# A change to a kernel

A Trainium2 kernel in Tile. Each change is traced through the code before it is run; then its result is given, and at the end why.

## The inputs

The reference program's inputs, by name, type and shape:

~~~text
x: float32 [4, 512, 256]
ctx_768: float32 [4, 64, 192]
L0_xattn_Wq: float32 [256, 256]
L0_xattn_bq: float32 [256]
L0_xattn_Wk: float32 [192, 256]
L0_xattn_bk: float32 [256]
L0_xattn_Wv: float32 [192, 256]
L0_xattn_bv: float32 [256]
L0_xattn_Wo: float32 [256, 256]
L0_xattn_bo: float32 [256]
L0_xattn_ln_g: float32 [256]
L0_xattn_ln_b: float32 [256]
L0_xattn_W1: float32 [256, 1024]
L0_xattn_b1: float32 [1024]
L0_xattn_W2: float32 [1024, 256]
L0_xattn_b2: float32 [256]
L1_xattn_Wq1: float32 [256, 1024]
L1_xattn_Wk1: float32 [256, 1024]
L1_xattn_Wv1: float32 [256, 1024]
L1_xattn_Wo1: float32 [1024, 256]
L1_xattn_bo1: float32 [256]
L1_xattn_Wq2: float32 [256, 1024]
L1_xattn_Wk2: float32 [192, 1024]
L1_xattn_Wv2: float32 [192, 1024]
L1_xattn_Wo2: float32 [1024, 256]
L1_xattn_bo2: float32 [256]
L1_xattn_Wp: float32 [256, 2048]
L1_xattn_bp: float32 [2048]
L1_xattn_Wf: float32 [1024, 256]
L1_xattn_bf: float32 [256]
L1_xattn_g1: float32 [256]
L1_xattn_b1: float32 [256]
L1_xattn_g2: float32 [256]
L1_xattn_b2: float32 [256]
L1_xattn_g3: float32 [256]
L1_xattn_b3: float32 [256]
L2_xattn_pre_w1: float32 [192, 256]
L2_xattn_pre_w2: float32 [256, 256]
L2_xattn_norm_w: float32 [4, 256]
L2_xattn_in_proj_w: float32 [4, 1024, 256]
L2_xattn_conv_w: float32 [4, 512, 4]
L2_xattn_conv_b: float32 [4, 512]
L2_xattn_x_proj_w: float32 [4, 48, 512]
L2_xattn_dt_proj_w: float32 [4, 512, 16]
L2_xattn_dt_proj_b: float32 [4, 512]
L2_xattn_A_log: float32 [4, 512, 16]
L2_xattn_D_param: float32 [4, 512]
L2_xattn_out_proj_w: float32 [4, 256, 512]
L2_xattn_final_norm_w: float32 [256]
L3_xattn_ln1_g: float32 [256]
L3_xattn_ln1_b: float32 [256]
L3_xattn_ln2_g: float32 [256]
L3_xattn_ln2_b: float32 [256]
L3_xattn_ln3_g: float32 [256]
L3_xattn_ln3_b: float32 [256]
L3_xattn_sa_wq: float32 [256, 256]
L3_xattn_sa_bq: float32 [256]
L3_xattn_sa_wk: float32 [256, 256]
L3_xattn_sa_bk: float32 [256]
L3_xattn_sa_wv: float32 [256, 256]
L3_xattn_sa_bv: float32 [256]
L3_xattn_sa_wo: float32 [256, 256]
L3_xattn_sa_bo: float32 [256]
L3_xattn_ca_wq: float32 [256, 256]
L3_xattn_ca_bq: float32 [256]
L3_xattn_ca_wk: float32 [256, 192]
L3_xattn_ca_bk: float32 [256]
L3_xattn_ca_wv: float32 [256, 192]
L3_xattn_ca_bv: float32 [256]
L3_xattn_ca_wo: float32 [256, 256]
L3_xattn_ca_bo: float32 [256]
L3_xattn_mlp_w1: float32 [1024, 256]
L3_xattn_mlp_b1: float32 [1024]
L3_xattn_mlp_w2: float32 [256, 1024]
L3_xattn_mlp_b2: float32 [256]
~~~

## The kernel

This version passes the check below. Parts that the changes do not touch are left out, as marked.

~~~python
from contextlib import ExitStack
import concourse.bass as bass
import concourse.tile as tile
from concourse import mybir
from concourse.masks import make_identity
from concourse._compat import with_exitstack
F32 = mybir.dt.float32
AF = mybir.ActivationFunctionType
ALU = mybir.AluOpType
AX = mybir.AxisListType
PSUM = bass.MemoryType.PSUM
DRAM = bass.MemoryType.DRAM
P = 128
# ... lines 14 to 16 left out
TPB = T // P
# ... lines 18 to 25 left out
EC = E // P
# ... lines 27 to 29 left out
PT = B * S
# ... lines 31 to 48 left out
class Pieces:
# ... lines 50 to 54 left out
    def evict(self, norms=1):
        for ev, ps in self.pend:
            ev(ps)
        self.pend.clear()
        for _ in range(norms):
            if self.norms and next(self.norms[0], 0) == 0:
                self.norms.pop(0)
# ... lines 62 to 68 left out
    def work_aside(self, n=1):
        for _ in range(min(n, len(self.aside))):
            mm, ev = self.aside.pop(0)
            tag, bufs = self.place
            self.pend.append((ev, mm(self.psum.tile([P, T], F32, name="ps_side", tag=tag, bufs=bufs))))
    def work(self, n=1, fill=1):
        for _ in range(n):
            queues = self.queues if fill else self.queues[:2]
            q = next((q for q in queues if q and (q[0][2] is None or q[0][2]())), None)
            if q is None:
                return
            fill -= q is self.fill
            mm, ev, _ = q.pop(0)
            self.pend.append((ev, mm()))
# ... lines 83 to 90 left out
    def empty(self):
        return not (any(self.queues) or self.norms or self.pend or self.aside)
# ... lines 93 to 95 left out
def kernel_body(ctx: ExitStack, tc: tile.TileContext, t: dict, out: bass.AP):
# ... lines 97 to 105 left out
    mean_w, mhalf = const[:, 0:1], const[:, 1:]
    nc.gpsimd.memset(mean_w, 1.0 / D)
    nc.gpsimd.memset(mhalf, -0.5)
    def col(name, i=0, n=1):
        at = _COL[name][0] + i
# ... lines 111 to 115 left out
    def load_w(pool, name, shape, p=P, src=None, **kw):
        w = pool.tile(shape, F32, name=f"w_{name}", **kw)
        nc.sync.dma_start(out=w, in_=(t[name] if src is None else src).rearrange("(c p) n -> p c n", p=p))
        return w
    turn = [0]
    def affine(dst, src, mul=None, add=None):
        turn[0] += 1
        if turn[0] % 2:
            if mul is None and add is None:
                nc.vector.tensor_copy(dst, src)
            elif mul is None:
                nc.vector.tensor_scalar(dst, src, add, None, ALU.add)
            elif add is None:
# ... lines 129 to 131 left out
        else:
            nc.scalar.activation(
                dst, src, AF.Identity, scale=1.0 if mul is None else mul, bias=0.0 if add is None else add
# ... lines 135 to 145 left out
    def ln_stats(pool, src, b):
# ... lines 147 to 151 left out
        rstd = pool.tile([P, TPB], F32, name="ln_rstd", tag="ln_rstd", bufs=2)
        nc.vector.tensor_scalar(rstd, mv[:, :, 1], EPS, None, ALU.add)
        nc.gpsimd.tensor_tensor(rstd, rstd, mhalf, ALU.pow)
        return mv, rstd
    def transposed(pool, psum, src, name, g=None, bb=None):
        dst = pool.tile([P, DC, T], F32, name=name, tag=name, bufs=2)
        for c in range(DC):
# ... lines 159 to 161 left out
            affine(dst[:, c, :], ps, None if g is None else col(g, c), None if bb is None else col(bb, c))
        return dst
    def ln_T(pool, psum, src, stats, b, g, bb):
        mv, rstd = stats
        xn = pool.tile([P, TPB, D], F32, name="xn", tag="xn")
        for j in range(TPB):
            i = b * TPB + j
            nc.vector.tensor_scalar(
                xn[:, j, :], src[:, i, :], mv[:, j, 0:1], rstd[:, j : j + 1], ALU.subtract, ALU.mult
# ... lines 171 to 176 left out
    def cross_kv(pool, psum, Wk, Wv, hd, bk=None, bv=None):
# ... lines 178 to 203 left out
        for b in range(B):
# ... lines 205 to 213 left out
            for r in range(2):
                q = slice(r * 64, (r + 1) * 64)
                if bv is None:
# ... lines 217 to 221 left out
    def cross_group(pool, psum, qT, j0, b, Kbd, Vbd, hd, Wo, add, dst):
# ... lines 223 to 225 left out
        for jj in range(2):
# ... lines 227 to 245 left out
            nc.vector.reciprocal(rs, rs)
# ... lines 247 to 270 left out
    def prefix_pass(pool, tmp, dram, store, A, far, h63, tail, to):
        xi, zs, dt, dtx = (store[:, i * 4 * PT : (i + 1) * 4 * PT].rearrange("p (m t) -> p m t", m=EC) for i in range(4))
        def by_pe(*pairs):
            done = []
            def on(mm, ev):
# ... lines 276 to 278 left out
                def ev_on(ps):
                    ev(ps)
                    done.append(1)
                return mm_on, ev_on
            to().aside.extend(on(mm, ev) for mm, ev in pairs)
            while len(done) < len(pairs):
# ... lines 285 to 316 left out
        for l in range(L):
# ... lines 318 to 326 left out
            rstd = pool.tile([P, 2], F32, name="prstd", tag="prstd")
            def scale(ps):
                nc.vector.tensor_scalar(rstd, ps[:, :2], EPS, None, ALU.add)
                nc.gpsimd.tensor_tensor(rstd, rstd, mhalf[:, :2], ALU.pow)
# ... lines 331 to 339 left out
            yield from by_pe(
                (
                    lambda ps: [
                        nc.tensor.matmul(
                            ps[:, k * P : (k + 1) * P],
                            rstd[:, k : k + 1].broadcast_to([P, P]),
# ... lines 346 to 359 left out
            def projected(z, m0):
# ... lines 361 to 366 left out
                def inputs(ps):
                    if z:
                        nc.scalar.copy(zs[:, m0 : m0 + 2, :].rearrange("p m t -> p (m t)"), ps)
# ... lines 370 to 373 left out
            for m0 in (0, 2):
                yield from by_pe(projected(0, m0))
                for i, xp in enumerate(xps):
                    m = m0 + i
                    to_x = xi[:, m, :].rearrange("p (b s) -> p b s", b=B)
# ... lines 379 to 393 left out
            for x in (xi, zs) if more else (xi,):
# ... lines 395 to 398 left out
            yield from by_pe(
                (
                    lambda ps: matmul_k(ps[:NX, :PT], [(w_xp[:, m, :], xi[:, m, :]) for m in range(EC)]),
# ... lines 402 to 431 left out
            nc.gpsimd.tensor_mul(dtx.rearrange("p m t -> p (m t)"), dtf, xi.rearrange("p m t -> p (m t)"))
# ... lines 433 to 442 left out
            def product(i):
                m = i // (NS // 2)
                hbs[i] = hb = tmp().tile([P, 2, PT], F32, name="phb", tag="phb", bufs=4)
                nc.gpsimd.tensor_mul(hb, dtx[:, m, :].unsqueeze(1).broadcast_to([P, 2, PT]), maps.pop((i, 0)))
# ... lines 447 to 451 left out
            def scan(i):
                dA, hb = (x.rearrange("p s t -> p (s t)") for x in (dAs.pop(i), hbs[i]))
                nc.vector.tensor_tensor_scan(hb, dA, hb, 0.0, ALU.mult, ALU.add)
            def behind(i):
                m, q = divmod(i, NS // 2)
                hb = hbs.pop(i)
# ... lines 458 to 463 left out
                bC = maps.pop((i, 1))
                if q == 0:
                    ys[m] = pool.tile([P, 2, PT], F32, name="py", tag="py", bufs=1)
# ... lines 467 to 473 left out
            def gated(m):
                y, z = ys.pop(m), zs[:, m, :]
                nc.gpsimd.tensor_scalar(y[:, 1, :], xi[:, m, :], col("l2_D", l * EC + m), None, ALU.mult)
# ... lines 477 to 500 left out
            if more:
                for _ in range(3):
                    yield
                yield from by_pe(
                    (
                        lambda ps: [
                            matmul_k(
                                ps[:, c * PT : (c + 1) * PT],
                                [(w_out[:, m, c * P : (c + 1) * P], zs[:, m, :]) for m in range(EC)],
# ... lines 510 to 517 left out
    def norm(pool, src, b, xns, bias=None, key=None, tag="xn", lag=1):
        mv = pool.tile([P, TPB, 2], F32, name="ln_mv", tag="ln_mv", bufs=3)
        rstd = pool.tile([P, TPB], F32, name="ln_rstd", tag="ln_rstd", bufs=3)
# ... lines 521 to 525 left out
        nc.vector.tensor_scalar(rstd, mv[:, :, 1], EPS, None, ALU.add)
        nc.gpsimd.tensor_tensor(rstd, rstd, mhalf, ALU.pow)
        for _ in range(lag):
            yield
        xn = src if tag is None else pool.tile([P, TPB, D], F32, name=tag, tag=tag)
        for j in range(TPB):
            i = b * TPB + j
            nc.vector.tensor_scalar(
                xn[:, j, :], src[:, i, :], mv[:, j, 0:1], rstd[:, j : j + 1], ALU.subtract, ALU.mult
            )
            if bias is not None:
                add_bias(src, bias, i)
            if j == TPB - 1:
                xns[b if key is None else key] = xn
            yield
    def features(pool, psum, xns, hTs, b, c, ln, tag="hT"):
# ... lines 542 to 548 left out
        def ev(ps):
            if ln is None:
# ... lines 551 to 558 left out
    def cross_stage(X, pool, psum, Kbd, Vbd, Wq, bq, Wo, W1, b1, W2, ln_q, ln_f, bias_q, bias_f, store=None, side=None, g_tiles=None):
# ... lines 560 to 563 left out
        at = {"wo": 0, "ff": 0}
# ... lines 565 to 575 left out
        def queries(b):
            if ln_q is None:
                xns[b] = X[:, b * TPB : (b + 1) * TPB, :]
            todo.prep.extend(features(pool, psum, xns, hTs, b, c, ln_q) for c in range(DC))
            todo.prep.extend(project(b, c) for c in range(DC))
        def out(g, jj):
# ... lines 582 to 587 left out
            def ev(ps):
                if ln_q is None:
# ... lines 590 to 598 left out
                if j == TPB - 1:
                    if ln_q is None:
                        xb, n0 = outs[b], 0
                        todo.norms.append(norm(pool, xb, 0, xf, key=b, tag=None))
                    else:
                        todo.norms.append(norm(pool, X, b, xf, bias_f, tag="xf"))
                    todo.prep.extend(features(pool, psum, xf, hF, b, c, ln_f, "hF") for c in range(DC))
            return mm, ev, lambda: g in ATs
        def half(b):
            todo.until(lambda: (b, 1) in hF and at["ff"] == b)
            if g_tiles is None:
# ... lines 610 to 621 left out
            todo.fill.extend(second(b, j) for j in range(TPB))
        def second(b, j):
# ... lines 624 to 628 left out
            def ev(ps):
                nc.vector.tensor_add(X[:, i, :], ps[:, :D], X[:, i, :])
                at["ff"] = b + (j == TPB - 1)
                if store is not None:
# ... lines 633 to 653 left out
        def divided(i):
# ... lines 655 to 657 left out
            nc.vector.reciprocal(rs, rs)
            for h in (slice(0, H // 2), slice(H // 2, H)):
                nc.gpsimd.tensor_mul(pr[:, h], pr[:, h], rs[:, h].unsqueeze(2).broadcast_to([P, H // 2, S]))
        def transposes(i):
# ... lines 662 to 664 left out
            prf = prs.pop(i).rearrange("p h s -> p (h s)")
# ... lines 666 to 671 left out
        def through_values(g):
            b = 2 * g // TPB
            po = psum.tile([P, 2, 2 * P], F32, name="ps_o", tag="po", bufs=1)
            pT = pTs.pop(g)
# ... lines 676 to 687 left out
            todo.front.extend(out(g, jj) for jj in range(2))
        with tc.manual_schedule():
            if ln_q is not None:
# ... lines 691 to 693 left out
            for i in range(NT + 3):
                b, j = divmod(i, TPB)
                if i < NT and j == 0:
                    if b >= 2:
                        half(b - 2)
                    if b < B - 1:
                        if ln_q is not None:
                            todo.norms.append(norm(pool, X, b + 1, xns, bias_q))
# ... lines 702 to 719 left out
            while todo.aside or todo.pend:
                todo.work_aside()
                todo.evict(0)
            assert todo.empty()
    def self_stage(X, pool, psum, wide, project, values, Wo, ln, bias, at_end=None, side=None):
# ... lines 725 to 737 left out
        at = {"chunk": -1, "pv": 0, "wo": 0}
# ... lines 739 to 774 left out
        def begin(n):
            b, g = divmod(n, G)
            if g == 0:
                prep.extend(features(pool, psum, xns, hTs, b, c, ln) for c in range(DC))
            prep.extend(projected(n, 0, k) for k in range(2))
            prep.extend(value(n, j) for j in range(TPB))
            prep.extend(projected(n, m, k) for m in range(1, 4) for k in range(2))
# ... lines 782 to 798 left out
        def softmaxed(k):
# ... lines 800 to 803 left out
            for h in range(2):
                ps = nms.pop((k, h))
# ... lines 806 to 813 left out
        def transposes(k, h):
            c, r = divmod(k, spc)
            hc = 2 * c + combos(k)[0][0] // 2
            for x in range(2 * h, 2 * h + 2):
# ... lines 818 to 820 left out
                pr = prs.pop((k, x))
# ... lines 822 to 830 left out
        def through_values(n_c):
            for _ in range(min(n_c, len(pv))):
                hc, t4 = pv.pop(0)
# ... lines 834 to 847 left out
                if t4 == TPB - 1:
                    for j in range(hpc):
                        pTs.pop((hc, j))
                    if half == 1:
                        finish(c)
        def finish(c):
# ... lines 854 to 858 left out
            rs = sums.pop(c)
# ... lines 860 to 875 left out
            if m == 3:
                at["pv"] = n + 1
                front.extend(projected_out(n, j) for j in range(TPB))
        with tc.manual_schedule():
# ... lines 880 to 884 left out
            for k in range(K + 4):
                n, r = divmod(k, SPG)
                if k < K and r == 0:
                    if n < NG - 1:
                        begin(n + 1)
                    elif at_end:
                        prep.append((lambda: None, lambda ps: at_end(), None))
                    if n % G == 0 and n // G < B - 1:
                        norms.append(norm(pool, X, n // G + 1, xns, bias, lag=6 if side else 1))
# ... lines 894 to 901 left out
                if back and k % spc == 0:
                    rs = sums[k // spc - 1]
                    nc.vector.reciprocal(rs, rs)
# ... lines 905 to 922 left out
                if back and (wide or (k - 1) % 2 == 1):
                    c, r1 = divmod(k - 1, spc)
                    hc = 2 * c + combos(k - 1)[0][0] // 2
                    pv.extend((hc, t4) for t4 in range(TPB))
            until(lambda: at["wo"] == NG)
            while todo.side or todo.aside or todo.pend:
# ... lines 929 to 931 left out
            assert todo.empty() and not pv
    def project_T(psum, dst, W, hT, scale=None, bias=None, m0=0):
        for m in range(0, dst.shape[1], 2):
# ... lines 935 to 938 left out
            if bias is None:
                affine(dst[:, m : m + 2, :], ps, scale)
            else:
                for k in range(2):
                    b_col = col(bias, m0 + m + k)
                    if scale is None:
# ... lines 945 to 975 left out
    def layer1(X, wp, w, ws, side, res):
        with ExitStack() as st:
# ... lines 978 to 980 left out
            def project(ps, k, m, hT, to=None):
                if hT is not None:
# ... lines 983 to 986 left out
            def values(ps, n, j, hT, V=None):
                g = n % 2
                if hT is not None:
# ... lines 990 to 1034 left out
    def gated_stage(X, pool, pn, psum, w, xns, bias, side, hT):
# ... lines 1036 to 1060 left out
        with tc.manual_schedule():
            todo.prep.extend(features(pool, psum, xns, hTs, 0, c, ("l1_g3", "l1_b3"), "hT0") for c in range(DC))
            for b in range(B):
                todo.until(lambda: (b, 1) in hTs)
                if b < B - 1:
                    todo.norms.append(norm(pn, X, b + 1, xns, bias))
                    todo.prep.extend(
# ... lines 1068 to 1079 left out
                    todo.work(1)
                    nc.vector.scalar_tensor_tensor(gT[:, f, :], ps[:, 0, :], col("l1_bp", f), ge, ALU.add, ALU.mult)
                    todo.evict(3)
                    if f in (1, 3, 5) and b < B - 1:
                        side.last(pool, 4)
                if b == B - 2:
                    side.last(pool, 40)
                todo.fill.extend(second(b, j) for j in range(TPB))
                if b >= B - 2:
                    for b1 in range(B - 1) if b == B - 2 else (b,):
                        todo.fill.extend(result(b1, c) for c in range(DC))
            while not todo.empty():
                todo.work(1)
                todo.evict()
    def load_l1(wp, n):
        if n in ("Wk2", "Wv2"):
            return load_w(wp, f"L1_{n}", [CP, 2, FF], CP, tag="w8")
        if n in ("Wo1", "Wo2", "Wf"):
            return load_w(wp, f"L1_{n}", [P, FF // P, D], tag="w8")
        if n in ("Wpa", "Wpg"):
            half = 0 if n == "Wpa" else FF
            return load_w(wp, f"L1_{n}", [P, DC, FF], src=t["L1_Wp"][:, half : half + FF], tag="w8")
        return load_w(wp, f"L1_{n}", [P, DC, FF], tag="w8")
    def softplus(dst, src, bias):
        nc.scalar.activation(dst, src, AF.Softplus, bias=bias)
    def layer2(hT, A, far, h63, tail, X, fw, wl, late):
        with ExitStack() as st:
            pool = st.enter_context(tc.tile_pool(name="a2", bufs=1))
            dram = st.enter_context(tc.tile_pool(name="scr", bufs=3, space=DRAM))
            psum = st.enter_context(tc.tile_pool(name="ps2", bufs=1, space=PSUM))
            NU = L * B
            PS = 2 * (NS // 2)
            US = 2 * PS
            FS = 10
            banks = [0, 1]
            held = {}
            def bank(name="m"):
                k = banks.pop(0)
                tl = psum.tile([P, T], F32, name=f"ps_{name}", tag=f"m{k}", bufs=1)
                held[id(tl)] = k, tl
                return tl
            wants = []
            def need(n, rank):
                me = (rank, n)
                while len(banks) < n + sum(k for r, k in wants if r < rank):
                    if me not in wants:
                        wants.append(me)
                    yield
                if me in wants:
                    wants.remove(me)
            def done(*tiles):
                banks.extend(held.pop(id(tl))[0] for tl in tiles)
            def load_layer(l):
                w = {
                    "x": load_w(wl, "inx", [P, DC, E], src=t["L2_in"][l][:, :E], tag="inx"),
                    "xp": load_w(wl, "xp", [P, EC, NX], src=t["L2_xp"][l], tag="xp", bufs=2),
                }
                w["dg"] = wl.tile([P, EC, 4, P], F32, name="w_dg", tag="dg")
                w["dD"] = wl.tile([P, EC, P], F32, name="w_dD", tag="dD", bufs=2)
                return w
            def load_late(l, w):
                w["z"] = load_w(wl, "inz", [P, DC, E], src=t["L2_in"][l][:, E:], tag="inz")
            units = [{} for _ in range(NU)]
            weights = {}
            def front(n):
                l, b = divmod(n, B)
                q = units[n]
                if b == 0:
                    weights[l] = load_layer(l)
                w = q["w"] = weights[l]
                h = hT[:, :, b, :]
                while n > 1 and not units[n - 2].get("hn_read"):
                    yield
                hn = q["hn"] = pool.tile([P, DC, T], F32, name="hn", tag="hn", bufs=2)
                nc.scalar.activation(hn, h, AF.Square)
                yield
                yield
                yield from need(1, 3)
                ps = bank("r")
                for i in range(TPB):
                    matmul_k(ps[:, i : i + 1], [(hn[:, c, i * P : (i + 1) * P], mean_w) for c in range(DC)])
                yield
                yield
                rstd = pool.tile([P, TPB], F32, name="rstd", tag="rstd")
                nc.vector.tensor_scalar(rstd, ps[:, :TPB], EPS, None, ALU.add)
                done(ps)
                if b == 0:
                    for m in range(EC):
                        nc.gpsimd.tensor_mul(
                            w["dg"][:, m],
                            ident.unsqueeze(1).broadcast_to([P, 4, P]),
                            col("l2_cw", (l * EC + m) * 4, 4).unsqueeze(2).broadcast_to([P, 4, P]),
                        )
                        yield
                    nc.gpsimd.tensor_mul(
                        w["dD"],
                        ident.unsqueeze(1).broadcast_to([P, EC, P]),
# ... lines 1177 to 1188 stand in the diff
                    nc.tensor.matmul(
                        rb[:, k * P : (k + 1) * P], rstd[:, k : k + 1].broadcast_to([P, P]), ident, start=True, stop=True
                    )
                yield
                yield
                yield
                for c in range(DC):
                    nc.vector.scalar_tensor_tensor(
                        hn[:, c, :], h[:, c, :], col("l2_nw", l * DC + c), rb, ALU.mult, ALU.mult
                    )
                done(rb)
                xi = q["xi"] = pool.tile([P, EC, T], F32, name="xi", tag="xi", bufs=2)
                cv = None
                def biased(m, cv):
                    nc.scalar.activation(xi[:, m, :], cv, AF.Identity, bias=col("l2_cb", l * EC + m))
                    done(cv)
                for m in range(EC):
                    if cv is not None:
                        biased(m - 1, cv)
                    yield from need(1, 3)
                    xp = pool.tile([P, 3 + T], F32, name="xp", tag="xp", bufs=2)
                    nc.gpsimd.tensor_copy(xp[:, 0:3], tail[:, l, b, m, :])
                    ps = bank("in")
                    matmul_k(ps, [(w["x"][:, c, m * P : (m + 1) * P], hn[:, c, :]) for c in range(DC)])
                    yield
                    yield
                    nc.scalar.copy(xp[:, 3:], ps)
                    done(ps)
                    yield from need(1, 3)
                    cv = bank("cv")
                    yield from in_halves(cv, [(w["dg"][:, m, j, :], xp[:, j : j + T]) for j in range(4)])
# ... lines 1220 to 1229 stand in the diff
                if b == 0:
                    w["dt"] = wl.tile([R, E], F32, name="w_dt", tag="dt")
                    nc.sync.dma_start(out=w["dt"], in_=t["L2_dt"][l])
                yield from need(1, 3)
                ps = bank("x")
                yield from in_halves(ps[:NX, :], [(w["xp"][:, m, :], xi[:, m, :]) for m in range(EC)])
                yield
                yield
                xd = q["xd"] = pool.tile([NX, T], F32, name="xd", tag="xd")
                nc.scalar.copy(xd, ps[:NX, :])
                done(ps)
                scr = q["scr"] = dram.tile([2, NS, T], F32, name="scr", tag="scr")
                scr0 = dram.tile([NS, 1], F32, name="scr0", tag="scr0")
                nc.scalar.dma_start(out=scr.rearrange("k s t -> (k s) t"), in_=xd[R:, :])
                nc.scalar.dma_start(out=scr0, in_=xd[R : R + NS, 0:1])
                for _ in range(6 if n > 1 else 3):
                    yield
                while n and units[n - 1].get("used0") != EC:
                    yield
                q["b0"] = pool.tile([P, NS], F32, name="b0", tag="b0")
                nc.sync.dma_start(out=q["b0"], in_=scr0.rearrange("s t -> (s t)").partition_broadcast(P))
                for _ in range(3):
                    yield
                q["fronted"] = True
            def step(n, pair):
                l, b = divmod(n, B)
                q = units[n]
                while "fronted" not in q:
                    yield
                w, xd, xi, b0 = q["w"], q["xd"], q["xi"], q["b0"]
                ms = (2 * pair, 2 * pair + 1)
                dt2 = pool.tile([P, 2, T], F32, name="dt", tag="dt", bufs=2)
                for i, m in enumerate(ms):
                    yield from need(1, 0)
                    ps = bank("dt")
                    nc.tensor.matmul(ps, w["dt"][:, m * P : (m + 1) * P], xd[:R, :], start=True, stop=True)
                    yield
# ... lines 1267 to 1273 stand in the diff
                    q["sized"] = True
                q["got", pair] = got = []
                for i, m in enumerate(ms):
                    dt = dt2[:, i, :]
                    dtx = pool.tile([P, T], F32, name="dtx", tag="dtx", bufs=4)
                    nc.gpsimd.tensor_mul(dtx, dt, xi[:, m, :])
                    h0 = pool.tile([P, NS], F32, name="h0", tag="h0", bufs=4)
                    nc.scalar.activation(h0, A[:, l, m, :], AF.Exp, scale=dt[:, 0:1])
                    yield
                    yield
                    i0 = pool.tile([P, NS], F32, name="i0", tag="i0", bufs=2)
                    nc.gpsimd.tensor_mul(i0, b0, dtx[:, 0:1].broadcast_to([P, NS]))
                    nc.gpsimd.tensor_mul(h0, h0, h63[:, l, b, m, :])
                    nc.gpsimd.tensor_add(h0, h0, i0)
                    yield
                    yield
                    nc.scalar.copy(dt[:, 0:1], far)
                    q["used0"] = q.get("used0", 0) + 1
                    got.append((dt, dtx, h0))
                    yield
            def gate(n):
                l, b = divmod(n, B)
                q = units[n]
                w, hn = q["w"], q["hn"]
# ... lines 1298 to 1303 stand in the diff
                    matmul_k(ps, [(hn[:, c, j * P : (j + 1) * P], w["z"][:, c, :]) for c in range(DC)])
                    yield
# ... lines 1306 to 1313 stand in the diff
                w, g, gT = q["w"], q["g"], q["gT"]
                if b == 0 and pair == 0:
                    w["out"] = load_w(wl, "out", [P, EC, D], src=t["L2_out"][l], tag="out")
                yield
                yield
                for i in range(2):
                    yield from need(1, 2)
                    ps = bank("gt")
                    for j in range(TPB):
                        nc.tensor.transpose(ps[:, j * P : (j + 1) * P], g[:, j, i * P : (i + 1) * P], ident)
                    yield
                    yield
                    nc.scalar.copy(gT[:, 2 * pair + i, :], ps)
                    done(ps)
                if pair == 0:
                    return
                for c in range(DC):
                    yield from need(1, 2)
                    ps = bank("out")
                    yield from in_halves(ps, [(w["out"][:, m, c * P : (c + 1) * P], gT[:, m, :]) for m in range(EC)])
                    yield
                    yield
                    yield
                    h = hT[:, c, b, :]
                    nc.vector.tensor_add(h, ps, h)
                    done(ps)
                q["done"] = True
            def tokens(b):
                while "done" not in units[(L - 1) * B + b]:
                    yield
                ss = pool.tile([P, TPB], F32, name="ss", tag="rstd")
                for j in range(0, TPB, 2):
                    yield from need(1, 1)
                    ps = bank("tk")
                    for k in range(2):
                        for c in range(DC):
                            nc.tensor.transpose(
                                ps[:, (2 * k + c) * P : (2 * k + c + 1) * P],
                                hT[:, c, b, (j + k) * P : (j + k + 1) * P],
                                ident,
                            )
                    yield
                    yield
                    x = X[:, b * TPB + j : b * TPB + j + 2, :]
                    for k in range(2):
                        nc.scalar.activation(
                            x[:, k, :], ps[:, k * D : (k + 1) * D], AF.Square, accum_out=ss[:, j + k : j + k + 1]
                        )
                    nc.vector.tensor_copy(x.rearrange("p a d -> p (a d)"), ps)
                    done(ps)
                nc.vector.tensor_scalar(ss, ss, 1.0 / D, EPS, ALU.mult, ALU.add)
                nc.gpsimd.tensor_tensor(ss, ss, mhalf, ALU.pow)
                for _ in range(4 if b < B - 1 else 1):
                    yield
                for j in range(TPB):
                    i = b * TPB + j
                    nc.vector.scalar_tensor_tensor(X[:, i, :], X[:, i, :], ss[:, j : j + 1], fw, ALU.mult, ALU.mult)
                    if j % 2:
                        yield
            bmap, dBus, dAs, hCs, ysum = {}, {}, {}, {}, {}
            def where(i):
                n, r = divmod(i, US)
                pair, r = divmod(r, PS)
                s2, k = divmod(r, 2)
                return n, pair, s2, k
            def maps(i, k):
                n, pair, s2, _ = where(i)
                tl = pool.tile([P, 2, T], F32, name=("bB", "bC")[k], tag=("bB", "bC")[k], bufs=3 + k)
                nc.sync.dma_start(out=tl, in_=units[n]["scr"][k, 2 * s2 : 2 * s2 + 2].partition_broadcast(P))
                bmap[i // 2, k] = tl
            def product(i):
                n, pair, s2, k = where(i)
                dtx = units[n]["got", pair][k][1]
                dBus[i] = dBu = pool.tile([P, 2, T], F32, name="dBu", tag="dBu", bufs=4)
                nc.gpsimd.tensor_mul(
                    dBu[:, :, 1:], dtx[:, 1:].unsqueeze(1).broadcast_to([P, 2, T - 1]), bmap[i // 2, 0][:, :, 1:]
                )
            def decay(i, j):
                n, pair, s2, k = where(i)
                l, b = divmod(n, B)
                m, s = 2 * pair + k, 2 * s2 + j
                if j == 0:
                    dAs[i] = psum.tile([P, 2, T], F32, name="ps_dA", tag="dA", bufs=2)
                dA = dAs[i][:, j, :]
                dt = units[n]["got", pair][k][0]
                nc.scalar.activation(dA, dt, AF.Exp, scale=A[:, l, m, s : s + 1])
            def begin(i):
                n, pair, s2, k = where(i)
                h0 = units[n]["got", pair][k][2]
                nc.scalar.copy(dBus[i][:, :, 0], h0[:, 2 * s2 : 2 * s2 + 2])
            def states(i):
                if on_gpsimd(i):
                    hC = pool.tile([P, 2, T], F32, name="hP", tag="hP", bufs=2)
                else:
                    hC = pool.tile([P, 2, T], F32, name="hC", tag="hC", bufs=4)
                hCs[i] = hC
                dA = dAs[i].rearrange("p s t -> p (s t)")
                to = hC.rearrange("p s t -> p (s t)") if on_gpsimd(i) else dA
                nc.vector.tensor_tensor_scan(
                    to, dA, dBus.pop(i).rearrange("p s t -> p (s t)"), 0.0, ALU.mult, ALU.add
                )
            def outputs_here(i):
                dA = dAs.pop(i)
                if not on_gpsimd(i):
                    nc.vector.tensor_mul(hCs[i], dA, bmap[i // 2, 1])
            def outputs(i):
                if on_gpsimd(i):
                    nc.gpsimd.tensor_mul(hCs[i], hCs[i], bmap[i // 2, 1])
            def add_up(i):
                n, pair, s2, k = where(i)
                q = units[n]
                if s2 == 0 and k == 0:
                    ysum[0] = y = psum.tile([P, TPB, 2 * P], F32, name="ps_y", tag="y")
                    for j in range(TPB):
                        for c in range(2):
                            m = 2 * pair + c
                            nc.tensor.matmul(
                                y[:, j, c * P : (c + 1) * P],
                                q["xi"][:, m, j * P : (j + 1) * P],
                                q["w"]["dD"][:, m, :],
                                start=(c == 0 and j % 2 == 0),
                                stop=False,
                                skip_group_check=True,
                            )
                y, hC = ysum[0], hCs.pop(i)
                for s in range(2):
                    for j in range(TPB):
                        nc.tensor.matmul(
                            y[:, j, k * P : (k + 1) * P],
                            hC[:, s, j * P : (j + 1) * P],
                            ident,
                            is_transpose=True,
                            start=False,
                            stop=(2 * s2 + s == NS - 1),
                            skip_group_check=True,
                        )
            def close_pair(n, pair):
                q = units[n]
# ... lines 1452 to 1458 stand in the diff
                    try:
                        next(gen)
# ... lines 1461 to 1472 stand in the diff
            ready = [False]
# ... lines 1474 to 1480 stand in the diff
                    if 0 <= n < NU and r == LAG + 1:
                        starts.append(gate(n))
                    if r == PS and 0 <= n + 1 < NU:
                        starts.append(step(n + 1, 0))
                    if i in (first, first + 8) or 0 <= n < NU - 2 and r == FS:
                        active.append(front(0 if i == first else 1 if i < 0 else n + 2))
                    if (NU - B + 1) * US <= i < NU * US and r == 20:
                        active.append(tokens(n - 1 - (NU - B)))
                    if i == NU * US + 2:
                        active.append(tokens(B - 1))
                    if i == (NU - 1) * US + 4:
# ... lines 1492 to 1498 stand in the diff
                        if 0 <= j < NU * US and j % 2 == 1:
                            maps(j - 1, k)
                    if i == -1:
                        for k in range(2):
                            decay(0, k)
                    if main and i + 1 < NU * US:
                        for k in range(2):
                            decay(i + 1, k)
                    if i == -1:
                        product(0)
                        product(1)
                        begin(0)
                    if main and i + 2 < NU * US:
                        product(i + 2)
                    if 0 <= i - 1 < NU * US:
                        outputs(i - 1)
                    e = i - LAG
                    closing = 0 < e <= NU * US and e % PS == 0
                    if closing:
                        en, er = divmod(e - 1, US)
                        close_pair(en, er // PS)
                        active.insert(0, gated(en, er // PS))
                    if main:
                        states(i)
                    if closing:
                        advance()
                        advance()
                    for j in (i - 3, i - 2):
                        if 0 <= j < NU * US and on_gpsimd(j) == (j == i - 3):
                            add_up(j)
                    if not closing:
                        advance()
                    if main:
                        outputs_here(i)
                    if 1 <= i + 2 < NU * US:
                        begin(i + 2)
                    if not closing:
                        advance()
                assert not active and len(banks) == 2
    def layer3(X, wa):
        with ExitStack() as st:
            wp = st.enter_context(tc.tile_pool(name="w3", bufs=1))
            Wcq = load_w(wp, "L3_cq", [P, DC, D])
            Wck = load_w(wp, "L3_ck", [CP, 2, D], CP)
            Wcv = load_w(wp, "L3_cv", [CP, 2, D], CP)
            Wco = load_w(wp, "L3_co", [P, DC, D])
            W1 = load_w(wp, "L3_w1", [P, DC, FF])
            W2 = load_w(wp, "L3_w2", [P, FF // P, D])
            bv, bo, cbv, cbo, mb2 = (row(wp, n) for n in ("l3_bv", "l3_bo", "l3_cbv", "l3_cbo", "l3_mb2"))
            with tc.tile_pool(name="a3s", bufs=1) as pool, tc.tile_pool(name="ps3s", bufs=1, space=PSUM) as psum:
                V2 = [pool.tile([P, TPB, T], F32, name=f"V{i}") for i in range(2)]
                for v in V2:
                    nc.gpsimd.memset(v, 0.0)
                def project(ps, k, m, hT, to=None):
                    if hT is not None:
                        matmul_k(ps, [(wa["qk"[k]][:, c, m * P : (m + 1) * P], hT[:, c, :]) for c in range(DC)])
                    elif k == 0:
                        nc.vector.tensor_scalar(to, ps, col("l3_bq", m), 0.25, ALU.add, ALU.mult)
                    else:
                        nc.vector.tensor_scalar(to, ps, col("l3_bk", m), None, ALU.add)
                def values(ps, n, j, hT, V=None):
                    if hT is not None:
                        matmul_k(ps[:, :D], [(hT[:, c, j * P : (j + 1) * P], wa["v"][:, c, :]) for c in range(DC)])
                        return None
                    V = V2[n % 2]
                    nc.vector.tensor_add(
                        V.rearrange("p c (h r) -> p c h r", r=32)[:, j, :, :16],
                        ps[:, :D].rearrange("p (h r) -> p h r", r=16),
                        bv.rearrange("p (h r) -> p h r", r=16),
                    )
                    return V
                self_stage(X, pool, psum, False, project, values, wa["o"], ("l3_g1", "l3_b1"), bo)
            with tc.tile_pool(name="a3c", bufs=1) as pool:
                with tc.tile_pool(name="ps3k", bufs=2, space=PSUM) as psum:
                    Kbd, Vbd = cross_kv(pool, psum, Wck, Wcv, 16, "l3_cbk", cbv)
                def store(i, x):
                    nc.sync.dma_start(out=out[i // TPB, (i % TPB) * P : (i % TPB + 1) * P, :], in_=x)
                with tc.tile_pool(name="ps3c", bufs=1, space=PSUM) as psum:
                    cross_stage(
                        X, pool, psum, Kbd, Vbd, Wcq, "l3_cbq", Wco, W1, "l3_mb1", W2,
# ... lines 1579 to 1590 left out
    class Beside:
        def __init__(self, stack):
# ... lines 1593 to 1595 left out
            self.now = None
            store = hT.rearrange("p c b t -> p (c b t)")
            self.steps = prefix_pass(
                self.pool, lambda: self.tmp, predram, store, A, far, h63, tail, lambda: self.now
            )
        def __call__(self, besides, psum, place):
            self.now = besides(psum, place, self.steps)
# ... lines 1603 to 1693 left out
~~~

## The check

Each version is built for the chip and then run in the instruction-level simulator with its race detector on. The run must end, and the outputs must be finite and agree with the reference within bounds. A version can fail by a data race, a semaphore race, a deadlock, NaN or inf, wrong values, a read of memory that it has not written, or a refusal by the build. The simulator fills memory that was never written with NaN and refuses most reads of bytes that still belong to an earlier tile. Tile gives a tile its slot at its first write; tiles of one tag take their slots in the order in which the code first writes them, while other ready work may be reordered; a deadlock over slots is found when the kernel is built. The race detector takes semaphore waits and drains, with what follows from them, as order. Queue order serves between TensorE's matmuls and transposes, except in the row-tile case below; on another engine it does not order a compute instruction's write after an earlier compute instruction's read, whatever the distance. It also counts as data races, when nothing orders them, two engines on one PSUM bank and 32-partition quadrant, reads included; two matmuls from different row tiles of one tiling mode into one bank and quadrant; and two Pool instructions in which different Q7 cores both read or both write the same 16 partitions, the cores being counted from each operand's start partition. A wait on an engine's compute instruction covers its earlier compute instructions. Most reads of SBUF or PSUM bytes last written under another tensor's name are refused, padding included.

## Change 1, to the kernel above

~~~diff
--- before.py
+++ after.py
@@ -1177,12 +1177,9 @@
                         col("l2_D", l * EC, EC).unsqueeze(2).broadcast_to([P, EC, P]),
                     )
                     yield
-                while n > 1 and softened[0] != now[0]:
-                    yield
-                nc.scalar.activation(rstd, rstd, AF.Sqrt)
-                yield
-                yield
-                nc.vector.reciprocal(rstd, rstd)
+                nc.gpsimd.tensor_tensor(rstd, rstd, mhalf, ALU.pow)
+                yield
+                yield
                 yield from need(1, 3)
                 rb = bank("rb")
                 for k in range(TPB):
@@ -1220,10 +1217,12 @@
                     yield
                     yield
                 biased(EC - 1, cv)
-                to_silu.append(xi)
+                mine = [xi[:, k : k + 2, :] for k in (0, 2)]
+                to_silu.extend(mine)
                 if n == 0:
                     flush_silu()
-                while to_silu:
+                    flush_silu()
+                while any(x is y for x in mine for y in to_silu):
                     yield
                 while n and "sized" not in units[n - 1]:
                     yield
@@ -1267,7 +1266,6 @@
                     nc.scalar.activation(dt2[:, i, :], ps, AF.Identity, bias=col("l2_dtb", l * EC + m))
                     done(ps)
                 softplus(dt2.rearrange("p m t -> p (m t)"), dt2.rearrange("p m t -> p (m t)"), 0.0)
-                softened[0] = now[0]
                 yield
                 yield
                 if pair == 1:
@@ -1298,6 +1296,7 @@
                 if b == 0:
                     load_late(l, w)
                 zs = q["zs"] = pool.tile([P, TPB, E], F32, name="zs", tag="zs")
+                q["zs_todo"] = [zs[:, k : k + 2, :] for k in (0, 2)]
                 for j in range(TPB):
                     yield from need(1, 2)
                     ps = bank("z")
@@ -1306,8 +1305,9 @@
                     yield
                     nc.scalar.copy(zs[:, j, :], ps)
                     done(ps)
+                    if j % 2:
+                        to_silu.append(q["zs_todo"][j // 2])
                 q["hn_read"] = True
-                to_silu.append(zs)
             def gated(n, pair):
                 l, b = divmod(n, B)
                 q = units[n]
@@ -1452,7 +1452,7 @@
                 if pair == 0:
                     q["gT"] = pool.tile([P, EC, T], F32, name="gT", tag="gT")
                 q["g"] = pool.tile([P, TPB, 2 * P], F32, name="g", tag="g")
-                assert not any(x is q["zs"] for x in to_silu)
+                assert not any(x is y for x in q["zs_todo"] for y in to_silu)
                 nc.vector.tensor_mul(q["g"], ysum[0], q["zs"][:, :, pair * 2 * P : (pair + 1) * 2 * P])
             def advance():
                 for gen in list(active):
@@ -1461,12 +1461,11 @@
                     except StopIteration:
                         active.remove(gen)
             LAG = 2
-            softened, now, to_silu = [None], [0], []
+            to_silu = []
             def flush_silu():
-                for r in to_silu:
-                    r = r.rearrange("p a b -> p (a b)")
+                if to_silu:
+                    r = to_silu.pop(0).rearrange("p a b -> p (a b)")
                     nc.scalar.activation(r, r, AF.Silu)
-                to_silu.clear()
             first = -(US + 12)
             last = NU * US + 32
             active = []
@@ -1474,7 +1473,6 @@
             with tc.manual_schedule():
                 for i in range(first, last):
                     n, r = divmod(i, US)
-                    now[0] = i
                     starts = []
                     if 0 <= n < NU and r == 0:
                         starts.append(step(n, 1))
@@ -1492,7 +1490,7 @@
                         late()
                     active[:0] = starts
                     main = 0 <= i < NU * US
-                    if main and r in (10, 15):
+                    if main and r in (5, 7, 10, 13, 16):
                         flush_silu()
                     for k, ahead in ((0, 5), (1, 4)):
                         j = i + ahead
~~~

### Trace

1. The hunks, in order.
 - Hunk 1: in `front`, the wait on `softened`, the ACT Sqrt and the DVE reciprocal become one Pool `pow` on `rstd` with `mhalf`.
 - Hunk 2: `xi` is queued for Silu as two halves, and `front` waits until neither half is queued.
 - Hunk 3: the `softened[0] = now[0]` mark in `step` goes.
 - Hunks 4 and 5: `zs` is queued in halves, after j=1 and j=3.
 - Hunk 6: the assert in `close_pair` tests both halves.
 - Hunks 7 and 8: `flush_silu` pops one entry, and `now` goes.
 - Hunk 9: flushes happen at r in (5, 7, 10, 13, 16), formerly (10, 15).

2. Is the `pow` legal? `rstd` is [P, TPB] in SBUF, written by `nc.vector.tensor_scalar(rstd, ps[:, :TPB], EPS, ...)`. `ln_stats` applies `nc.gpsimd.tensor_tensor(rstd, rstd, mhalf, ALU.pow)` to a tile of the same shape, so `mhalf` has the width, and it is filled by the memset at the start. Pool touches no PSUM here. The value (ms+EPS)^-0.5 equals the old reciprocal of the square root. The reader is the `rb` matmul, a cross-engine dependency on a named tile that gets its semaphore. Closed.

3. Silu queue. US = 4*(NS//2) and PS = 2*(NS//2). The NS line is left out. `r == 20`, the flush at 16 and the `first + 8` scheme fit NS = 16, giving US = 32 and PS = 16, which the steps below use. `gate(n)` starts at r=3, and each trip `i` has two advances, called a and b. Its j=0 matmul is at 3a and its copy at 4a; j=1 is copied at 5a, j=2 at 6a, j=3 at 7a. Flushes precede the advances of their trip. Half 0 therefore enters after flush 5 and half 1 after flush 7. If two `xi` halves are already queued, flushes 5 and 7 take them and 10 and 13 take `zs`. If `xi` comes between, slots 7, 10, 13 and 16 still cover four entries. `close_pair(n, 0)` is at r=18 (e = i-2 = 16), so its assert holds.

4. Are the identity tests sound? `mine` and `q["zs_todo"]` keep the very slice objects that are appended, and `x is y` compares those. For n == 0 two flushes drain both halves, since `front(1)` starts 8 trips later and has queued nothing. Closed.

5. What went with the removed wait? `while n > 1 and softened[0] != now[0]: yield` also held `front(n+2)` back until the softplus of a `step`. `step(n+1, 0)` starts at r = PS = 16, so its softplus came no earlier than 17a. Every write further down in `front` was held back with it. The question is which buffers relied on that delay.

6. `hn` has bufs=2 and its own guard, `units[n - 2].get("hn_read")`, set at about 7a. Closed. `xd` is guarded by `"sized"`, and `b0` by `used0 != EC`. Closed. `xi` is `tag="xi", bufs=2` with no guard of its own, so `xi` of unit n+2 takes the slot of unit n.

7. Last reader of `xi[n]`: `add_up` with s2 == 0 and k == 0 opens a `y` tile and issues matmuls on `q["xi"][:, m, ...]` with m = 2*pair + c. For pair 1 that is item j with r = 16. It is called at i = j+2, or at j+3 if `on_gpsimd(j)`, so at r=18 or r=19. At r=18 `closing` is true, and both advances come before the `add_up` loop.

8. First write of `xi[n+2]`: `biased(0, cv)` at the top of m=1. Take a unit n+2 with b != 0. `front(n+2)` is appended at r = FS = 10.
 - 10a: Square; 10b: yield.
 - 11a: bank "r" and its matmuls; 11b: yield.
 - 12a: `rstd`, `done`, `pow`; 12b: yield.
 - 13a: `rb` matmuls; 13b and 14a: yields.
 - 14b: `hn` scaled, m=0 "in" matmul; 15a: yield.
 - 15b: copy into `xp`, bank "cv", `in_halves` begins. Its body is left out; one yield between halves is taken.
 - 16a: second half and yield; 16b: yield.
 - 17a: `biased(0, cv)` writes `xi[n+2]`.
 Even with three more yields inside `in_halves` the write lands at 18b, still ahead of `add_up` at r=18.

9. Could a bank shortage push this later? There are two banks. `gated(n-1, 1)` starts at 2a: transposes at 3a and 4a, outputs at 5a and 7a, last `done` at 9a. `gate(n)` is over at 7a. `front(n+1)` has its halves flushed at 5 and 7, uses bank "x" from 7a to 8b, and needs none after that; it is fronted near 13a. `tokens` starts at r=20. `step(n+1, 0)` takes one bank at 16a while `front(n+2)` already holds "cv". Nothing delays 17a.

10. How did the old code fare? The flush at r=10 put fronting near 16a and the softplus near 17b. The reciprocal was then at 18b and the first `biased` near 22b, after the reads at 18 or 19. The old order was legal because of the removed wait.

11. Does the b == 0 case differ? The `dg` products take four yields and `dD` one, which moves `biased(0)` to about 19b, just after `add_up`. Units with b != 0 get no such delay. `if b < B - 1` and `B - 2` through the file imply B > 1, so they exist.

12. Consequence. The release of `xi[n]` depends on all its accessors, including the `add_up` matmul at r >= 18. Inside `tc.manual_schedule()` the code order stands. ACT reaches `biased(0)` at 17a and needs the slot. PE still has, before that `add_up`, the m=1 "cv" matmuls of about 18a, which read `xp`. That `xp` is filled by `nc.scalar.copy(xp[:, 3:], ps)`, which sits behind `biased(0)` on ACT. The Trainium skill's PSUM page says the ScalarE queue is strict FIFO and matmuls run in program order. So ACT waits for PE's `add_up`, and PE waits for ACT's copy. This is a closed cycle over a slot.

13. Might it show as a race or stale read instead? No: Tile withholds the slot until its release, so the bytes are not overwritten. The build finds the slot wait that cannot be met.

14. Weighing. The `pow`, the Silu counts and the asserts close. The fault is the early `xi` allocation, first met at unit 0 or 1 with `front(2)` or `front(3)`. It rests on NS = 16 and a short `in_halves`, the latter with slack. The forecast is a deadlock over the `xi` slots.

Verdict before the run: it deadlocks (chance of passing: 14 in 100).

### Result

The version deadlocked.

~~~text
DeadlockException: Deadlock detected!
Tile xi_10342 (needed by I-10417, InstActivation from kernel.py::1200) is waiting for a slot of tag 'xi' (without tag= or offset=, a tile's tag is its name) of pool 'a2' (bufs=2); all of that tag's slots are held by xi_9802, xi_9853.
Tile bC_10588 (needed by I-10589, InstDMACopy from kernel.py::1382) is waiting for a slot of tag 'bC' (without tag= or offset=, a tile's tag is its name) of pool 'a2' (bufs=4); all of that tag's slots are held by bC_10348, bC_10398, bC_10468, bC_10536.
If the tiles on a line above must be live at the same time, raise bufs= for their tag or give some of them another tag.
  line 1688, in kernel: with tile.TileContext(nc) as tc:
~~~

## Trying a fix

Step 12 found this cycle. `xi_10342`, needed by I-10417 at line 1200, is the `xi` write in `biased`; `xi_9802` and `xi_9853` hold both slots. `bC_10588` and its four holders likely stall behind it. The first `biased` must follow unit n-2's last `add_up` read.

~~~diff
--- before.py
+++ after.py
@@ -1212,4 +1212,6 @@
                     nc.scalar.copy(xp[:, 3:], ps)
                     done(ps)
+                    while n > 1 and not units[n - 2].get("xi_read"):
+                        yield
                     yield from need(1, 3)
                     cv = bank("cv")
@@ -1436,4 +1438,5 @@
                                 skip_group_check=True,
                             )
+                    q["xi_read"] = pair == 1
                 y, hC = ysum[0], hCs.pop(i)
                 for s in range(2):
~~~

The flag is raised after pair 1's `dD` matmuls, at r=18 or 19, so the first `biased` comes near 20b, behind them and still before the old 22b. The wait holds no bank, and `add_up` needs no generator, so it ends. The risk is lateness: `xi` halves reaching the queue after flush 7 could leave `got` missing at `product`, or trip the `zs` assert. The count leaves some trips over, so a pass is likely. Chance of passing: 84 in 100.

The patched version passed the check.

The run confirms that holding `front(n+2)` until `xi_read` clears the deadlock; the patched version was not run on a chip. It cures the fault. The first `cv` matmuls wait too, though they write no `xi`. The `pow` and split Silu stay. The order after unit n-2 comes from `bufs=2`; with a third slot the write would have to follow unit n-3 instead. The forecast's trips rest on left-out lines: NS and `in_halves`.

## Why change 1 failed

The deciding rule is in the check: a tile gets its slot at its first write, so with `bufs=2` unit n+2's first write needs every access to unit n's `xi` finished. Before the change, `while n > 1 and softened[0] != now[0]` gave that order without naming `xi`: it stood before the Sqrt, and it kept the write behind the `dD` matmuls.

On a chip. The build stops while the instructions are being ordered, so no program exists and nothing reaches a chip.

The trace in hindsight. The forecast was right. Steps 5 to 8 decided it, and step 12 gives the cycle.

Recounted, 12a for `pow`, 13a for `rb`, 14b for the first "in" matmul and 17a for `biased(0)` hold, as do 18b and 22b for the old order.

NS = 16 and the yields of `in_halves` were guesses over left-out lines. The ids fit them: I-10417 lies between bC_10398 and bC_10468, likely trips 17 and 19. Step 14 left open whether unit 0's or unit 1's slot is missed first; the ids likely point to unit 0's. The review of buffers in step 6 did not list `rstd`, whose tag is shared with `ss`; the patched version passed with it unchanged.

To carry over. When a wait is removed from a generator under a manual schedule, list every tile of a reused slot first written after it, and compare the new trip of that write with the trip of the last access to the tile whose slot it takes.
